# A change to a kernel

A Trainium2 kernel in raw Bass. Each change is traced through the code before it is run; then its result is given, and at the end why.

## The inputs

The reference program's inputs, by name, type and shape:

~~~text
x: float32 [3125, 256]
src: int32 [50000]
dst: int32 [50000]
edge_type_8: int32 [50000]
edge_weight: float32 [50000]
L0_gnn_weight: float32 [256, 256]
L0_gnn_attn_l: float32 [4, 64]
L0_gnn_attn_r: float32 [4, 64]
L0_ffn_W_fx: float32 [256, 512]
L0_ffn_b_fx: float32 [512]
L0_ffn_W_x: float32 [256, 512]
L0_ffn_b_x: float32 [512]
L0_ffn_W_slice: float32 [64, 64]
L0_ffn_b_slice: float32 [64]
L0_ffn_W_q: float32 [64, 64]
L0_ffn_W_k: float32 [64, 64]
L0_ffn_W_v: float32 [64, 64]
L0_ffn_W_out: float32 [512, 256]
L0_ffn_b_out: float32 [256]
L0_ffn_temperature: float32 [1, 8, 1, 1]
L1_gnn_W1: float32 [256, 128]
L1_gnn_b1: float32 [128]
L1_gnn_W2: float32 [128, 64]
L1_gnn_b2: float32 [64]
L1_gnn_W3: float32 [64, 128]
L1_gnn_b3: float32 [128]
L1_gnn_W4: float32 [128, 256]
L1_gnn_b4: float32 [256]
L1_ffn_gate_w: float32 [256, 16]
L1_ffn_gate_b: float32 [16]
L1_ffn_w1: float32 [16, 256, 512]
L1_ffn_b1: float32 [16, 512]
L1_ffn_w2: float32 [16, 512, 256]
L1_ffn_b2: float32 [16, 256]
L1_ffn_gamma: float32 [256]
L1_ffn_beta: float32 [256]
L2_gnn_ln6_g: float32 [256]
L2_gnn_ln6_b: float32 [256]
L2_gnn_W6: float32 [256, 256]
L2_gnn_b6: float32 [256]
L2_gnn_ln7_g: float32 [256]
L2_gnn_ln7_b: float32 [256]
L2_gnn_W7: float32 [256, 256]
L2_gnn_b7: float32 [256]
L2_gnn_Wp: float32 [256, 256]
L2_gnn_bp: float32 [256]
L2_ffn_sW1: float32 [256, 256]
L2_ffn_sb1: float32 [256]
L2_ffn_sW2: float32 [256, 128]
L2_ffn_sb2: float32 [128]
L2_ffn_sW3: float32 [128, 256]
L2_ffn_sb3: float32 [256]
L2_ffn_eW1: float32 [4, 256, 128]
L2_ffn_eb1: float32 [4, 128]
L2_ffn_eW2: float32 [4, 128, 64]
L2_ffn_eb2: float32 [4, 64]
L2_ffn_eW3: float32 [4, 64, 256]
L2_ffn_eb3: float32 [4, 256]
L2_ffn_gW: float32 [256, 4]
L2_ffn_gb: float32 [4]
L3_gnn_weight: float32 [8, 256, 256]
L3_gnn_bias: float32 [256]
L3_ffn_gate_w: float32 [256, 8]
L3_ffn_gate_b: float32 [8]
L3_ffn_w1: float32 [8, 256, 1024]
L3_ffn_b1: float32 [8, 1024]
L3_ffn_w2: float32 [8, 1024, 256]
L3_ffn_b2: float32 [8, 256]
~~~

## The kernel

This version passes the check below. Parts that the changes do not touch are left out, as marked.

~~~python
from contextlib import ExitStack, contextmanager
import concourse.bass as bass
from concourse import mybir
F32 = mybir.dt.float32
I32 = mybir.dt.int32
BF16 = mybir.dt.bfloat16
ALU = mybir.AluOpType
ACT = mybir.ActivationFunctionType
AX = mybir.AxisListType.X
N = 3125
T = 25
P = N // T
D = 256
K2 = D // 128
E = 50000
EC = E // 128
EREST = E - 128 * EC
U = 8
ET = -(-(EC + 1) // U) * U
R = 16
ST = -(-((E + T * 127) // 128) // R) * R
# ... lines 22 to 45 left out
    _, values = nc.values_load_multi_w_load_instructions(
        kmap[0:1, bass.ds(at, n)], engines=(engine,), min_val=0, max_val=keys - 1,
        skip_runtime_bounds_check_because="counting_sort makes keys of 0..keys-1")
    return values
@contextmanager
def stage(nc, g):
# ... lines 52 to 58 left out
    def leave(eng):
        eng.drain().then_inc(g.phase_done, 1)
        eng.wait_ge(g.phase_done, everyone)
    for engine in (g.block.sync, g.block.scalar, g.block.tensor, g.block.vector):
        engine(leave)
def bufs(nc, ctx, tag):
    def sb(name, shape, dt=F32):
        return ctx.enter_context(nc.sbuf_tensor(f"{tag}_{name}", shape, dt))
    def ps(name, shape, dt=F32):
        return ctx.enter_context(nc.psum_tensor(f"{tag}_{name}", shape, dt))
    def sem(name):
        return ctx.enter_context(nc.semaphore(f"{tag}_{name}"))
    return sb, ps, sem
def constants(nc, g):
    with ExitStack() as ctx:
        sb, ps, sem = bufs(nc, ctx, "const")
        filled, shaped = sem("filled"), sem("shaped")
        block = ctx.enter_context(stage(nc, g))
        @block.gpsimd
        def _(pool):
            pool.memset(g.ident[:, :], 0.0).then_inc(filled, 1)
            pool.memset(g.tri[:, :], 1.0).then_inc(filled, 1)
            pool.iota(g.iota[:, :], pattern=[[1, ST]], base=0, channel_multiplier=0,
# ... lines 82 to 86 left out
            pool.wait_ge(filled, 2)
# ... lines 88 to 90 left out
                               base=0, pattern=[[1, 128]], channel_multiplier=-1).then_inc(shaped, 1)
            pool.wait_ge(shaped, 2)
        @block.vector
        def _(dve):
# ... lines 95 to 108 stand in the diff
        self.nc, self.src, self.dst = nc, src, dst
        self.st = sb("st", [128, T, 6])
        self.mean, self.spread, self.var, self.std, self.rstd, self.shift = (
# ... lines 112 to 114 left out
    def start_dve(self, dve):
        nc, st, mean, spread, var = self.nc, self.st, self.mean, self.spread, self.var
        for t in range(T):
            nc.vector.bn_stats(st[0:P, t, :], self.src[0:P, t, :])
# ... lines 119 to 149 left out
def layer_norm(nc, g, tag, src, dst):
    with ExitStack() as ctx:
        sb, ps, sem = bufs(nc, ctx, tag)
        norm = Norm(nc, sb, sem, src, dst)
        block = ctx.enter_context(stage(nc, g))
        @block.vector
        def _(dve):
            norm.start_dve(dve)
            for t in range(norm.DVE_TILES):
                norm.tile_dve(t)
        @block.scalar
        def _(act):
            norm.start_act(act)
            for t in range(norm.DVE_TILES, T):
                norm.tile_act(t)
def linear(nc, g, tag, src, width, w_dram, bias_dram, nout, finish, prepare=None, turn=None, table=None,
# ... lines 166 to 169 left out
    with ExitStack() as ctx:
        sb, ps, sem = bufs(nc, ctx, tag)
# ... lines 172 to 179 left out
        w_loaded, b_loaded, c_loaded, prepared = (sem(m) for m in ("w_loaded", "b_loaded", "c_loaded", "prepared"))
        turned, turn_read, multiplied, put_away = (sem(m) for m in ("turned", "turn_read", "multiplied", "put_away"))
        stored = sem("stored")
        norm = Norm(nc, sb, sem, norm_of, src) if norm_of is not None else None
        block = ctx.enter_context(stage(nc, g))
        @block.sync
        def _(sp):
# ... lines 187 to 192 left out
            if not in_sbuf:
                sp.dma_start(w[0:rows], w_dram.rearrange("(k p) n -> p k n", p=rows)).then_inc(w_loaded, 16)
            if bias is not None:
                sp.dma_start(bias[:, :], bias_dram.partition_broadcast(128)).then_inc(b_loaded, 16)
# ... lines 197 to 204 left out
            for loads, loaded in ((column_loads, c_loaded), (not in_sbuf, w_loaded), (bias is not None, b_loaded)):
                if loads:
                    sp.wait_ge(loaded, 16 * loads)
# ... lines 208 to 267 left out
def counting_sort(nc, g, tag, key, p, keys, n, pos, hot, base=None, kmap=None, slots=0, tiles=None, beside=None, prepare=None):
    with ExitStack() as ctx:
        sb, ps, sem = bufs(nc, ctx, tag)
# ... lines 271 to 274 left out
        counted, summed, hot_made = sem("counted"), sem("summed"), sem("hot_made")
        block = ctx.enter_context(stage(nc, g))
# ... lines 277 to 317 left out
        def _(pool):
            if beside is not None:
                pool.wait_ge(hot_made, 1)
                beside(pool)
        @block.tensor
        def _(pe):
            pe.wait_ge(counted, 1)
            nc.tensor.matmul(pE[0:p, 0:keys], g.tri[0:p, 0:p], total[0:p], start=True, stop=True)
            nc.tensor.matmul(pC[0:p, 0:keys], g.ones[0:p, 0:p], total[0:p], start=True,
                             stop=True).then_inc(summed, 1)
# ... lines 328 to 343 left out
def add_windows(nc, g, e):
    @g.block.gpsimd
    def _(pool):
        for w in range(NW):
            add_window(nc, g, pool, w, e)
        pool.wait_ge(g.counts_added, 16 * (EC + 1))
# ... lines 350 to 360 left out
def cells_of_edges(nc, g, ctx, src, dst, eweight, x_dram, XS):
    sb, ps, sem = bufs(nc, ctx, "edges")
# ... lines 363 to 369 left out
    cleared, loaded, blank, striped, x_loaded = (sem(m) for m in ("cleared", "loaded", "blank", "striped", "x_loaded"))
    ids_ready, ids_turned, digits_made, digits_stored = (
        sem(m) for m in ("ids_ready", "ids_turned", "digits_made", "digits_stored"))
# ... lines 373 to 376 left out
        psb, pps, _ = bufs(nc, passing, "cells")
# ... lines 378 to 417 left out
            def _(act):
                act.wait_ge(striped, 1)
                act.wait_ge(loaded, 96)
                for j in range(T):
                    if j == FIRST_FILLS:
                        act.wait_ge(digits_stored, 16 * DIGITS)
                    act.dma_start(g.count_cells[j * 128:(j + 1) * 128, :],
                                  e.stripe[:, MIDDLE - j * P:MIDDLE - j * P + N]).then_inc(g.counts_filled, 16)
            @block.tensor
            def _(pe):
                pe.wait_ge(ids_ready, 1)
                for c in range(ET // NT):
                    last = nc.tensor.transpose(pturn[0:NT, c, :], g.cell_id[:, c * NT:(c + 1) * NT], g.ident[:, :])
                last.then_inc(ids_turned, 1)
# ... lines 432 to 510 left out
class Earlier:
    RING, SCORES, SAME, BEHIND = 4, 2, 4, 2
    def __init__(self, nc, g, e, ctx):
        sb, ps, sem = bufs(nc, ctx, "same")
        self.nc, self.g, self.e = nc, g, e
        self.same = sb("same", [128, self.SAME, WT * 128], BF16)
        self.found, self.first = sb("found", [128, ET]), sb("first", [128, WT])
# ... lines 518 to 522 left out
        self.loaded = [sem(f"loaded{j}") for j in range(self.RING)]
        self.copied, self.scored, self.compared, self.found_ready = (
            sem(m) for m in ("copied", "scored", "compared", "found_ready"))
        self.same_used, self.summed, self.sums_read = (sem(m) for m in ("same_used", "summed", "sums_read"))
    def load(self, sp):
# ... lines 528 to 559 left out
        last = nc.tensor.matmul(self.scores[:, k % self.SCORES, n:n + 128], self.ident[:, :], self.later[:, :],
                                start=False, stop=True)
# ... lines 562 to 571 left out
    def add(self, pe, k):
# ... lines 573 to 584 left out
        if a == WT - 1:
            nc.tensor.matmul(totals, self.nothing[:, :], self.nothing[:, 0:WT * PARTS], start=False,
                             stop=True).then_inc(self.summed, 1)
    def close(self, dve, w):
# ... lines 589 to 591 left out
        dve.wait_ge(self.summed, w + 1)
# ... lines 593 to 602 left out
def cells_and_degrees(nc, g, e):
    with ExitStack() as ctx:
        sb, ps, sem = bufs(nc, ctx, "deg")
# ... lines 606 to 613 left out
            def _(sp):
                same.load(sp)
# ... lines 616 to 643 left out
            def _(act):
                for k in range(ET):
                    same.compare(act, k)
# ... lines 647 to 668 left out
        with stage(nc, g) as block:
# ... lines 670 to 683 left out
            def _(act):
                act.wait_ge(d1, 1)
                nc.scalar.activation(g.dinv1[0:P], g.dinv1[0:P], ACT.Sqrt).then_inc(d2, 1)
                nc.scalar.activation(g.dinv2[0:P], g.dinv2[0:P], ACT.Sqrt).then_inc(d2, 1)
def add_weights(nc, g, first, last):
    rows = g.weight_cells.rearrange("r (c a) -> (r c) a", a=1)
# ... lines 690 to 696 stand in the diff
                                        in_=g.cell_weight[:, t:t + 1], in_offset=None, compute_op=ALU.add
                                        ).then_inc(g.weights_added, 16)
        if last == NW:
            pool.wait_ge(g.weights_added, 16 * (EC + 1))
def aggregate(nc, g, tag, acc, table, width, weighted=False, field=0, loads=()):
    QUAD, BANKS = 4, 8
    with ExitStack() as ctx:
        sb, ps, sem = bufs(nc, ctx, tag)
        idx = sb("idx", [128, ST], I32)
        got = sb("got", [128, R, width])
        hot = sb("hot", [128, R, P])
        pp = ps("pp", [128, BANKS, 512])
        staged, hot_ready, multiplied, added = sem("staged"), sem("hot_ready"), sem("multiplied"), sem("added")
        gathered = g.moved
        before = [g.count(j, 16 * (ST // R)) - 16 * (ST // R) for j in range(R)]
# ... lines 712 to 719 stand in the diff
            nc.scalar.copy(idx[:, :], g.slots[:, 0:ST, field]).then_inc(staged, 1)
        @block.gpsimd
        def _(pool):
            pool.wait_ge(staged, 1)
            for n in range(ST):
                j = n % R
                if n >= R and n % 2 == 0:
                    pool.wait_ge(multiplied, (n - R) // 2 + 1)
                pool.indirect_dma_start(out=got[:, j, :], out_offset=None, in_=table[:, :],
                                        in_offset=bass.IndirectOffsetOnAxis(ap=idx[:, n:n + 1], axis=0)
                                        ).then_inc(gathered[j], 16)
        @block.tensor
        def _(pe):
            for n in range(ST):
                j = n % R
                pe.wait_ge(gathered[j], 16 * (n // R + 1) + before[j])
# ... lines 736 to 740 left out
                if n % 2 == 1:
                    last.then_inc(multiplied, 1)
        def one_hots(n):
            m = min(QUAD, ST - n)
            nc.vector.tensor_tensor(hot[:, n % R:n % R + m, :], wide(g.iota[:, 0:P], 128, m, P),
                                    g.slots[:, n:n + m, 1:2].broadcast_to([128, m, P]), ALU.is_equal).then_inc(hot_ready, 1)
        @block.vector
        def _(dve):
            one_hots(0)
            one_hots(QUAD)
            for n in range(ST):
                if n % QUAD == 0:
                    keys = load_keys(nc, mybir.EngineType.DVE, g.kmap, n, QUAD, T)
                    if n + 2 * QUAD < ST:
                        if n >= 2 * QUAD:
                            dve.wait_ge(multiplied, (n - QUAD) // 2)
# ... lines 757 to 759 left out
                dve.wait_ge(multiplied, n // 2 + 1)
# ... lines 761 to 764 left out
def store(nc, g, tag, dram, src, width, done=None, value=16):
    with ExitStack() as ctx:
        stored = done or ctx.enter_context(nc.semaphore(f"{tag}_stored"))
        block = ctx.enter_context(stage(nc, g))
        @block.sync
        def _(sp):
            sp.dma_start(dram.rearrange("(p t) d -> p t d", p=P), src[0:P, :, 0:width]).then_inc(stored, 16)
            sp.wait_ge(stored, value)
def layer0_gnn(nc, g, a, e, XS):
    with ExitStack() as ctx:
        sb, ps, sem = bufs(nc, ctx, "l0g")
# ... lines 776 to 779 left out
        w_loaded = sem("w_loaded")
        cells_and_degrees(nc, g, e)
        with stage(nc, g) as block:
            @block.sync
            def _(sp):
                sp.dma_start(w[:, :, 0:D], a["L0_gnn_weight"].rearrange("(k p) n -> p k n", p=128)).then_inc(w_loaded, 16)
                sp.dma_start(att[:, 0, :], a["L0_gnn_attn_l"].rearrange("h d -> (h d)").partition_broadcast(128)).then_inc(w_loaded, 16)
                sp.dma_start(att[:, 1, :], a["L0_gnn_attn_r"].rearrange("h d -> (h d)").partition_broadcast(128)).then_inc(w_loaded, 16)
            @block.vector
            def _(dve):
                dve.wait_ge(w_loaded, 48)
                for k, out in ((0, wl[:, :, :]), (1, w[:, :, D:D + 4])):
                    nc.vector.tensor_tensor(turned_att[:, :, :], w[:, :, 0:D], wide(att[:, k, :], 128, K2, D), ALU.mult)
                    dve.drain()
                    nc.vector.tensor_reduce(out, turned_att[:, :, :].rearrange("p k (h d) -> p k h d", h=4), AX, ALU.add)
                    dve.drain()
                dve.wait_ge(e.gathered, e.all_gathered)
# ... lines 797 to 805 left out
        with stage(nc, g) as block:
            @block.vector
            def _(dve):
                dve.wait_ge(g.counts_filled, 16 * T)
                dve.wait_ge(g.weights_filled, 16 * T)
# ... lines 811 to 836 left out
            def _(act):
                act.wait_ge(centred, 1)
                nc.scalar.activation(AL[0:P], AL[0:P], ACT.Exp).then_inc(powers, 1)
HEADS, GROUPS = 8, 64
C4 = HEADS * GROUPS // 128
def layer0_ffn(nc, g, a):
    with ExitStack() as ctx:
        sb, ps, sem = bufs(nc, ctx, "f0")
# ... lines 845 to 855 left out
            loaded, spread, made = sem1("loaded"), sem1("spread"), sem1("made")
            block = sub.enter_context(stage(nc, g))
            @block.sync
            def _(sp):
                sp.dma_start(wxT[:, :, :], a["L0_ffn_W_x"].rearrange("(h c) d -> c h d", c=64)).then_inc(loaded, 16)
                sp.dma_start(wsl[:, :], a["L0_ffn_W_slice"]).then_inc(loaded, 16)
                with nc.allow_non_contiguous_dma("a few hundred values"):
                    sp.dma_start(bx[:, :], a["L0_ffn_b_x"].rearrange("(h c) -> c h", c=64)).then_inc(loaded, 16)
                sp.dma_start(bsl[:, :], a["L0_ffn_b_slice"].partition_broadcast(128)).then_inc(loaded, 16)
                sp.dma_start(temp[:, :], a["L0_ffn_temperature"].rearrange("a h b c -> (a h b c)").partition_broadcast(128)).then_inc(loaded, 16)
                sp.wait_ge(loaded, 80)
# ... lines 867 to 885 left out
            def _(pe):
                pe.wait_ge(loaded, 80)
                pe.wait_ge(spread, 1)
                for h in range(HEADS):
                    cols = slice(h * GROUPS, (h + 1) * GROUPS)
                    for k in range(K2):
                        nc.tensor.matmul(pw[:, k, cols], wxT[:, h, k * 128:(k + 1) * 128], wsl[:, :],
                                         start=True, stop=True)
                    last = nc.tensor.matmul(pb[:, cols], bxw[:, h, :], wsl[:, :], start=True, stop=True)
                last.then_inc(made, 1)
# ... lines 896 to 922 left out
            def _(act):
                for c in range(T // G):
                    sw, _ = group(c)
                    act.wait_ge(centred, c + 1)
                    nc.scalar.activation(sw, sw, ACT.Exp).then_inc(powers, 1)
# ... lines 928 to 937 left out
                def _(act):
                    for t in range(T):
                        if t >= G:
                            act.wait_ge(used, t - G + 1)
                        nc.scalar.copy(xs[0:P, t % G, :], SW[0:P, t, :]).then_inc(staged, 1)
# ... lines 943 to 957 left out
                def _(dve):
                    nc.vector.memset(xe[:, :, D:D + 1], 1.0)
                    for t in range(T):
                        if t >= G:
                            dve.wait_ge(used, t - G + 1)
                        nc.vector.tensor_copy(xe[0:P, t % G, 0:D], g.XN[0:P, t, :]).then_inc(staged_x, 1)
                    dve.wait_ge(opened, 1)
                    nc.vector.tensor_copy(S[:, :, :], pS[:, :, 0:D + 1])
# ... lines 966 to 974 left out
        sb, ps, sem = bufs(nc, ctx, "sa")
# ... lines 976 to 980 left out
        ST_ = sb("ST", [128, K2, HG])
# ... lines 982 to 985 left out
        loaded, pe_done, dve_done, act_done, moved = (sem(m) for m in ("loaded", "pe_done", "dve_done", "act_done", "moved"))
        block = ctx.enter_context(stage(nc, g))
# ... lines 988 to 1032 left out
        def _(act):
            act.wait_ge(dve_done, 5)
            nc.scalar.activation(att[:, :, :], att[:, :, :], ACT.Exp, scale=64 ** -0.5).then_inc(act_done, 1)
# ... lines 1036 to 1075 left out
def layer1_table(nc, g, a):
    Z128 = g.XN[:, :, 0:128]
    linear(nc, g, "g1a", g.XN, D, a["L1_gnn_W1"], None, 128, scaled(nc, Z128, g.dinv1), norm_of=g.X)
    with stage(nc, g) as block:
        @block.sync
        def _(sp):
            sp.dma_start(g.bins.rearrange("(p r) d -> p r d", p=128),
                         wide(g.zeros[:, 0:D], 128, g.bins.shape[0] // 128, D)).then_inc(g.cleared, 16)
# ... lines 1084 to 1087 left out
def layer1_gnn(nc, g, a, sort):
# ... lines 1089 to 1092 left out
    with ExitStack() as ctx:
        sb, ps, sem = bufs(nc, ctx, "g1")
# ... lines 1095 to 1097 left out
        b1, b2, b3, b4 = sb("b1", [128, 128]), sb("b2", [128, 64]), sb("b3", [128, 128]), sb("b4", [128, D])
# ... lines 1099 to 1102 left out
        loaded = [sem(f"loaded{j}") for j in range(BLOCKS)]
        sort.rooms(ctx)
        w_loaded, summed, acc_read, u_ready, turned, turn_read = (
            sem(m) for m in ("w_loaded", "summed", "acc_read", "u_ready", "turned", "turn_read"))
        made, made_read, third_ready, fourth_ready = (sem(m) for m in ("made", "made_read", "third_ready", "fourth_ready"))
        block = ctx.enter_context(stage(nc, g))
        @block.sync
        def _(sp):
            for out, name in ((w2, "W2"), (w3, "W3"), (w4, "W4")):
                sp.dma_start(out[:, :], a["L1_gnn_" + name]).then_inc(w_loaded, 16)
            for out, name in ((b1, "b1"), (b2, "b2"), (b3, "b3"), (b4, "b4")):
                sp.dma_start(out[:, :], a["L1_gnn_" + name].partition_broadcast(128)).then_inc(w_loaded, 16)
            for i in range(4 * T):
                if i == BLOCKS:
                    sort.load(sp, a)
                if i >= BLOCKS:
                    sp.wait_ge(summed, i - BLOCKS + 1)
# ... lines 1120 to 1124 left out
        def _(pe):
# ... lines 1126 to 1138 left out
            pe.wait_ge(w_loaded, 16 * 7)
            for p in range(4):
# ... lines 1141 to 1146 left out
                for j in range(T + 2):
                    if j < T:
# ... lines 1149 to 1155 left out
                        last.then_inc(summed, 1)
# ... lines 1157 to 1180 left out
        def _(dve):
            sort.clear(dve)
            dve.wait_ge(w_loaded, 16 * 7)
            for p in range(4):
                for j in range(T + 2):
                    if j < T:
# ... lines 1187 to 1190 left out
                        dve.wait_ge(summed, i + 1)
# ... lines 1192 to 1204 left out
                    if p >= 2 and j >= 2:
# ... lines 1206 to 1213 left out
                        else:
                            nc.vector.tensor_tensor(tmp2[0:P, :], psL[0:P, m % 2, 0:D], b4[0:P, :], ALU.add).then_inc(made_read, 1)
                            dve.drain()
                            nc.vector.tensor_tensor(g.X[0:P, j - 2, :], tmp2[0:P, :], g.X[0:P, j - 2, :], ALU.add)
                        dve.drain()
                    if j < T:
                        sort.step(dve, i)
                        dve.drain()
AT_ONCE = 8
class EdgeSort:
    TOTALS, OFFSETS, RANKS, ROWS = 2, 9, 12, 39
    def __init__(self, nc, g, ctx):
# ... lines 1226 to 1233 stand in the diff
        self.key, self.pos, self.pad, self.tmp, self.hot, self.run, self.one = (
            sb(m, [128, ET]) for m in ("key", "pos", "pad", "tmp", "hot", "run", "one"))
        self.each = sb("each", [128, 5, ET], BF16)
        self.tiles, self.padrow = sb("tiles", [1, ST]), sb("padrow", [128, 1])
# ... lines 1238 to 1240 left out
    def load(self, sp, a):
        g, loaded = self.g, self.loaded
        sp.wait_ge(self.cleared, 3)
        load_edges(self.nc, g, "sort", sp, self.raw, (a["src"], a["dst"], a["edge_type_8"]), loaded)
        weight = a["edge_weight"]
        sp.dma_start(self.tmp[:, 0:EC], weight[0:128 * EC].rearrange("(p t) -> p t", p=128)).then_inc(loaded, 16)
        sp.dma_start(self.tmp[0:EREST, EC:EC + 1], weight[128 * EC:E].rearrange("(p t) -> p t", t=1)).then_inc(loaded, 16)
        sp.wait_ge(self.blank, 1)
        sp.dma_start(g.slots_dram[0:128 * ST, :].rearrange("(p t) f -> p t f", p=128), g.slots[:, 0:ST, :]).then_inc(self.filled, 16)
    def clear(self, dve):
        nc, g = self.nc, self.g
        nc.vector.memset(self.raw[:, :, :], 0).then_inc(self.cleared, 1)
        nc.vector.memset(self.rec[:, :, :], 0.0).then_inc(self.cleared, 1)
        nc.vector.memset(self.tmp[:, :], 0.0).then_inc(self.cleared, 1)
# ... lines 1255 to 1260 left out
        nc.vector.memset(g.slots[:, :, 1], -1.0).then_inc(self.blank, 1)
# ... lines 1262 to 1264 left out
    def sums_of_totals(self, pe):
        nc, g = self.nc, self.g
        pe.wait_ge(self.counted, 1)
        nc.tensor.matmul(self.sums[:, 0, 0:T], g.tri[:, :], self.total[:, :], start=True, stop=True)
        nc.tensor.matmul(self.sums[:, 1, 0:T], g.ones[:, 0:128], self.total[:, :], start=True, stop=True).then_inc(self.summed, 1)
# ... lines 1270 to 1275 left out
    def step(self, dve, i):
# ... lines 1277 to 1296 left out
        if self.TOTALS <= i < self.TOTALS + 5:
# ... lines 1298 to 1300 left out
            if i == self.TOTALS + 4:
                dve.drain().then_inc(self.counted, 1)
            else:
                dve.drain()
        if i == self.OFFSETS:
            dve.wait_ge(self.summed, 1)
# ... lines 1307 to 1330 left out
        if i == self.ROWS:
# ... lines 1332 to 1347 left out
            nc.vector.tensor_copy(self.row[:, :], pos[:, :]).then_inc(self.placed, 1)
# ... lines 1349 to 1363 left out
def layer2_gnn(nc, g, a, sort):
    layer_norm(nc, g, "g2n", g.X, g.XN)
    with ExitStack() as ctx:
        sb, ps, sem = bufs(nc, ctx, "g2")
# ... lines 1368 to 1380 left out
        loaded = [sem(f"loaded{j}") for j in range(BLOCKS)]
        w_loaded, summed, acc_read, u_ready, turned, turn_read = (
            sem(m) for m in ("w_loaded", "summed", "acc_read", "u_ready", "turned", "turn_read"))
        made, made_read, var_ready, std_ready = (sem(m) for m in ("made", "made_read", "var_ready", "std_ready"))
        block = ctx.enter_context(stage(nc, g))
# ... lines 1386 to 1403 left out
        def _(pe):
# ... lines 1405 to 1421 left out
            pe.wait_ge(w_loaded, 16 * 7)
            for p in range(2):
                if p == 1:
                    pe.wait_ge(made_read, T)
                for j in range(T + 2):
                    if j < T:
# ... lines 1428 to 1434 left out
                        last.then_inc(summed, 1)
# ... lines 1436 to 1440 left out
        def _(act):
            act.wait_ge(w_loaded, 16 * 7)
# ... lines 1443 to 1465 left out
        def _(dve):
            dve.wait_ge(w_loaded, 16 * 7)
            for p in range(2):
                for j in range(T + 2):
                    if j < T:
                        i = p * T + j
                        x, to = g.XN[0:P, j, :], u[0:P, i % 2, :]
                        dve.wait_ge(summed, i + 1)
# ... lines 1474 to 1492 left out
                    if p == 1 and j >= 2:
# ... lines 1494 to 1497 left out
                        nc.vector.tensor_tensor(g.X[0:P, j - 2, :], tmp2[0:P, :], g.X[0:P, j - 2, :], ALU.add)
                        dve.drain()
def layer3_table(nc, g, a, sort):
    layer_norm(nc, g, "g3n", g.X, g.XN)
    NR = a["L3_gnn_weight"].shape[0]
    NC = NR * D // 512
    with ExitStack() as ctx:
        sb, ps, sem = bufs(nc, ctx, "g3")
# ... lines 1506 to 1509 left out
        w_loaded, b_loaded, staged, turned, turn_read = (sem(m) for m in ("w_loaded", "b_loaded", "staged", "turned", "turn_read"))
        multiplied, put_away, turn = sem("multiplied"), sem("put_away"), sem("turn")
        stored = [sem(f"stored{j}") for j in range(G)]
        relations = g.relations.rearrange("(p t r) d -> t p (r d)", r=NR, p=P)
        block = ctx.enter_context(stage(nc, g))
        @block.sync
        def _(sp):
# ... lines 1517 to 1522 stand in the diff
                    for lo, hi in STRIPS:
                        sp.dma_start(relations[bass.ds(i * G + j, 1), lo:hi].rearrange("a p n -> p (a n)"),
# ... lines 1525 to 1533 stand in the diff
            pe.wait_ge(w_loaded, 16 * K2)
            with pe.Fori(0, T // G) as i:
                for j in range(G):
                    pe.wait_ge(staged, i * G + j + 1)
# ... lines 1538 to 1542 left out
                for j in range(G):
                    pe.wait_ge(turn_read, i * G + j + 3)
                    for c in range(NC):
# ... lines 1546 to 1550 left out
                        last.then_inc(multiplied, 1)
        @block.scalar
        def _(act):
            act.sem_inc(turned, G)
            act.sem_inc(turn_read, 2)
            with act.Fori(0, T // G) as i:
                for j in range(G):
                    act.wait_ge(turned, i * G + j + 1)
                    nc.scalar.copy(xs[0:P, j, :], row(g.XN, i * G + j)).then_inc(staged, 1)
                for j in range(G):
                    act.wait_ge(turned, i * G + j + 1 + G)
                    nc.scalar.copy(xT[:, j, :, :], psT[:, j % 3, 0:K2 * P].rearrange("p (k r) -> p k r", k=K2)).then_inc(turn_read, 1)
        @block.vector
        def _(dve):
# ... lines 1565 to 1567 left out
            dve.wait_ge(b_loaded, 16)
            nc.vector.tensor_tensor(g.X[0:P], g.X[0:P], wide(bias[0:P, :], P, T, D), ALU.add)
            with dve.Fori(0, T // G) as i:
                for j in range(G):
                    dve.wait_ge(stored[j], (i + 1) * 32)
                    for c in range(NC):
                        dve.wait_ge(multiplied, (i * G + j) * NC + c + 1)
                        nc.vector.tensor_copy(ys[0:P, j, c * 512:(c + 1) * 512], psO[0:P, c, :]).then_inc(put_away, 1)
def route(nc, g, tag, logits, n, first, softmax_first=False, hot=None, weight=None):
    with ExitStack() as ctx:
        sb, ps, sem = bufs(nc, ctx, tag)
# ... lines 1579 to 1582 left out
        block = ctx.enter_context(stage(nc, g))
# ... lines 1584 to 1620 left out
        def _(act):
            if softmax_first:
                act.wait_ge(centred, 1)
                nc.scalar.activation(L, L, ACT.Exp).then_inc(powers, 1)
            act.wait_ge(centred, 2 if softmax_first else 1)
            nc.scalar.activation(weight[0:P, :, 1], weight[0:P, :, 1], ACT.Exp).then_inc(powers, 1)
# ... lines 1627 to 1629 left out
    linear(nc, g, tag, g.XN, D, w, b, n, put, norm_of=g.X, more_loads=more_loads)
def layer1_ffn(nc, g, a):
    NE, _, F = a["L1_ffn_w1"].shape
    KF = F // 128
    SLOTS = (2 * N + NE * 127) // 128
    AHEAD = 4
    assert SLOTS % AHEAD == 0
    with ExitStack() as ctx:
        sb, ps, sem = bufs(nc, ctx, "f1")
# ... lines 1639 to 1642 left out
        b1, b1_loaded = sb("b1", [128, NE, KF]), sem("b1_loaded")
        def load_experts(sp):
            with nc.allow_non_contiguous_dma("a bias per column of the hidden layer"):
                sp.dma_start(b1[:, :, :], a["L1_ffn_b1"].rearrange("e (f p) -> p e f", p=128)).then_inc(b1_loaded, 16)
# ... lines 1647 to 1652 left out
        with ExitStack() as sub:
# ... lines 1654 to 1661 left out
            placed, kept = sem1("placed"), sem1("kept")
            scattered, done = g.moved[0], g.count(0, 32 * T)
            block = sub.enter_context(stage(nc, g))
            @block.sync
            def _(sp):
                for lo, hi in STRIPS:
                    sp.dma_start(g.table256.rearrange("(p t) d -> p t d", p=P)[lo:hi], g.XN[lo:hi]).then_inc(kept, 16)
                sp.wait_ge(kept, 32)
            @block.vector
            def _(dve):
                nc.vector.tensor_copy(posi[:, :], posf[:, :]).then_inc(placed, 1)
                nc.vector.tensor_scalar(posf[:, :], posf[:, :], float(128 * SLOTS - 1), None, ALU.min)
                dve.drain()
                nc.vector.tensor_copy(posg[:, :], posf[:, :])
            add_weights(nc, g, 0, EARLY_WINDOWS)
            @block.gpsimd
            def _(pool):
                pool.wait_ge(g.cleared, 16)
                pool.wait_ge(placed, 1)
                for t in range(T):
                    for k in range(2):
                        pool.indirect_dma_start(out=g.bins[:, :],
                                                out_offset=bass.IndirectOffsetOnAxis(ap=posi[:, 2 * t + k:2 * t + k + 1], axis=0),
                                                in_=g.XN[:, t, :], in_offset=None).then_inc(scattered, 16)
            add_weights(nc, g, EARLY_WINDOWS, NW)
        with ExitStack() as sub:
# ... lines 1688 to 1699 left out
            x_loaded, b_loaded, w1_loaded = ([sem1(f"{m}{j}") for j in range(AHEAD)] for m in ("x_loaded", "b_loaded", "w1_loaded"))
# ... lines 1701 to 1795 left out
            def _(dve):
                dve.sem_inc(y_put, 2)
                with dve.Fori(0, BODIES) as i:
                    for j in range(AHEAD):
                        n = AHEAD * i + j
                        dve.wait_ge(b_loaded[j], (i + 1) * 16)
                        dve.wait_ge(stored[j % 2], (2 * i + j // 2 + 1) * 16)
                        dve.wait_ge(y_made, n + 1)
                        nc.vector.tensor_tensor(ys[:, j % 2, :], pY[:, j % 2, 0:D], b[:, j, :], ALU.add).then_inc(y_put, 1)
        with ExitStack() as sub:
            sb1, ps1, sem1 = bufs(nc, sub, "f1y")
            Y = [g.w2[:, k * T * D:(k + 1) * T * D].rearrange("p (t d) -> p t d", t=T) for k in range(2)]
            C = T // G
            gathered, done = g.moved[0:C], [g.count(c, 32 * G) for c in range(C)]
            results_stored = 4 * g.phase
# ... lines 1811 to 1814 left out
                def _(sp):
                    sp.dma_start(beta[:, :], a["L1_ffn_beta"].partition_broadcast(128)).then_inc(loaded, 16)
                    sp.dma_start(gamma[:, :], a["L1_ffn_gamma"].partition_broadcast(128)).then_inc(loaded, 16)
                    for lo, hi in STRIPS:
                        sp.dma_start(g.XN[lo:hi], g.table256.rearrange("(p t) d -> p t d", p=P)[lo:hi]).then_inc(reloaded, 16)
                @block.gpsimd
                def _(pool):
                    pool.wait_ge(g.phase_done, results_stored)
                    for t in range(T):
                        for k in range(2):
                            pool.indirect_dma_start(out=Y[k][:, t, :], out_offset=None, in_=g.results[:, :],
                                                    in_offset=bass.IndirectOffsetOnAxis(ap=posg[:, 2 * t + k:2 * t + k + 1], axis=0)
                                                    ).then_inc(gathered[t // G], 16)
# ... lines 1828 to 1843 left out
                def _(dve):
                    nc.vector.tensor_tensor(Y[0][0:P], Y[0][0:P], wide(gamma[0:P, :], P, T, D), ALU.mult)
                    dve.drain()
                    nc.vector.tensor_tensor(g.X[0:P], g.X[0:P], Y[0][0:P], ALU.add)
def layer2_ffn(nc, g, a):
    NE, _, H1 = a["L2_ffn_eW1"].shape
    H2 = a["L2_ffn_eW2"].shape[2]
    with ExitStack() as ctx:
        sb, ps, sem = bufs(nc, ctx, "f2")
# ... lines 1853 to 1858 left out
        loaded = sem("loaded")
# ... lines 1860 to 1881 left out
            def _(dve):
                nc.vector.tensor_tensor(hot[0:P], hot[0:P], weight[0:P].rearrange("p t (k a) -> p t k a", a=1)
                                        .broadcast_to([P, T, 2, NE]), ALU.mult)
                dve.drain()
                nc.vector.tensor_tensor(coef[0:P], hot[0:P, :, 0, :], hot[0:P, :, 1, :], ALU.add)
# ... lines 1887 to 1896 left out
        block = ctx.enter_context(stage(nc, g))
# ... lines 1898 to 1958 left out
        def _(dve):
# ... lines 1960 to 1963 left out
            with dve.Fori(0, T // G) as i:
                for j in range(G):
                    n = i * G + j
                    for q in range(NE + 1):
# ... lines 1968 to 1973 left out
                        else:
                            last = nc.vector.scalar_tensor_tensor(
                                out=acc[0:P, :] if q < NE else row(g.X, n), in0=part, scalar=row(coef, n, q - 1, q),
# ... lines 1977 to 1979 left out
def layer3_ffn(nc, g, a):
    NE, _, F = a["L3_ffn_w1"].shape
    KF = F // 128
    C = -(-(5 * N) // (4 * NE))
    CS = 4
    with ExitStack() as ctx:
        sb, ps, sem = bufs(nc, ctx, "f3")
# ... lines 1987 to 1991 left out
        b1, b2 = sb("b1", [128, NE, KF]), sb("b2", [128, 2, D])
        b_loaded, loaded = sem("b_loaded"), [sem(f"loaded{j}") for j in range(2)]
        def load_expert(sp, ex, j):
# ... lines 1995 to 2008 stand in the diff
            L = logits[0:P]
            @block.vector
            def _(dve):
# ... lines 2012 to 2026 left out
            def _(act):
                act.wait_ge(centred, 1)
                nc.scalar.activation(L, L, ACT.Exp).then_inc(powers, 1)
        with ExitStack() as sub:
# ... lines 2031 to 2033 left out
            placed = sem1("placed")
            scattered, done = g.moved[0], g.count(0, 16 * T)
            block = sub.enter_context(stage(nc, g))
            @block.vector
            def _(dve):
# ... lines 2039 to 2055 left out
                nc.vector.tensor_tensor(to[0:P], pos[0:P], away[0:P], ALU.add).then_inc(placed, 1)
            @block.gpsimd
            def _(pool):
                pool.wait_ge(placed, 1)
                for t in range(T):
# ... lines 2061 to 2067 stand in the diff
            hT, ys = sb1("hT", [128, KF, CS * 128]), sb1("ys", [128, 2, CS, D])
            pT, pH, pY = (ps1(m, [128, 2, 512]) for m in ("pT", "pH", "pY"))
            stored = [sem1(f"stored{j}") for j in range(2)]
            x_turned, x_read, h_made, h_read, y_made, y_put, used = (
                sem1(m) for m in ("x_turned", "x_read", "h_made", "h_read", "y_made", "y_put", "used"))
            bins = g.bins[0:NE * CS * 128, :].rearrange("(e s p) d -> e p s d", p=128, s=CS)
            results = g.results[0:NE * CS * 128, :].rearrange("(e s p) d -> e p s d", p=128, s=CS)
            block = sub.enter_context(stage(nc, g))
            @block.sync
# ... lines 2077 to 2082 stand in the diff
                    for j in range(2):
                        sp.wait_ge(used, 2 * i + j + 1)
                        load_rows(bass.ds(2 * i + j + 2, 1), j)
                        load_expert(sp, bass.ds(2 * i + j + 2, 1), j)
# ... lines 2087 to 2111 left out
            def _(act):
                act.wait_ge(b_loaded, 16 * NE)
                act.sem_inc(h_read, 2)
                with act.Fori(0, NE // 2) as i:
                    for j in range(2):
# ... lines 2117 to 2120 left out
                        for f in range(KF):
                            act.wait_ge(h_made, n * KF + f + 1)
                            nc.scalar.activation(hT[:, f, :], pH[:, f % 2, :], ACT.Relu,
                                                 bias=row(b1, n, f, f + 1, p=128)).then_inc(h_read, 1)
                        act.wait_ge(y_put, (n + 1) * CS + 2)
                        act.dma_start(results[bass.ds(n, 1)].rearrange("a p s d -> p (a s) d"), ys[:, j, :, :]).then_inc(stored[j], 16)
# ... lines 2127 to 2141 left out
        with ExitStack() as sub:
            sb1, ps1, sem1 = bufs(nc, sub, "f3y")
            Y, flag, const = sb1("Y", [128, T, D]), sb1("flag", [128, T, D], I32), sb1("const", [128, 3])
            GROUPED = T // G
# ... lines 2146 to 2151 stand in the diff
                for c in range(GROUPED):
                    sp.wait_ge(finished, c + 1)
                    for lo, hi in STRIPS:
                        sp.dma_start(result[lo:hi, c * G:(c + 1) * G, :], g.X[lo:hi, c * G:(c + 1) * G, :]).then_inc(stored, 16)
# ... lines 2156 to 2161 stand in the diff
                                            ).then_inc(gathered[t // G], 16)
            @block.vector
            def _(dve):
                for k, value in enumerate((0.0, 1e4, -1e4)):
                    nc.vector.memset(const[:, k:k + 1], value)
                largest = 3.4028234663852886e38
                for c in range(GROUPED):
                    dve.wait_ge(gathered[c], done[c])
                    tiles = slice(c * G, (c + 1) * G)
                    y, f, x = Y[0:P, tiles], flag[0:P, tiles], g.X[0:P, tiles]
# ... lines 2172 to 2183 left out
def build(nc, a, out):
    with ExitStack() as ctx:
        def sb(name, shape, dt=F32):
            return ctx.enter_context(nc.sbuf_tensor(name, shape, dt))
# ... lines 2188 to 2190 left out
        g.X = sb("X", [128, T, D])
# ... lines 2192 to 2198 left out
        g.kmap = sb("kmap", [1, ST], I32)
        g.dinv1 = sb("dinv1", [128, T])
        g.dinv2 = sb("dinv2", [128, T])
        asb, _, _ = bufs(nc, ctx, "added")
        g.cell_row, g.cell_weight = asb("row", [128, ET], I32), asb("weight", [128, ET])
        cells = ExitStack()
        csb, _, _ = bufs(nc, cells, "cells")
        g.cell_id, g.cell_off, g.cell_count, g.trash = (csb(m, [128, ET]) for m in ("id", "off", "count", "trash"))
        g.count_cells = dram("count_cells", (T * 128, N))
        g.weight_cells = dram("weight_cells", (T * 128, N))
        g.digits_dram = dram("digits_dram", (DIGITS, ET, 128), BF16)
        g.slots_dram = dram("slots_dram", (128 * (ST + ET - EC), 4))
        g.table256 = dram("table256", (N, D))
        g.relations = dram("relations", (8 * N, D))
        g.bins = dram("bins", (68 * 128, D))
        g.results = dram("results", (64 * 128, D))
        g.moved = [ctx.enter_context(nc.semaphore(f"moved{j}")) for j in range(R)]
        sent = [0] * R
        def count(j, n):
            sent[j] += n
# ... lines 2219 to 2263 stand in the diff
    import concourse.bacc as bacc
    from concourse.bass_utils import run_bass_kernel_spmd as run
    nc = bacc.Bacc("TRN2", target_bir_lowering=False, num_devices=1)
# ... lines 2267 to 2276 left out
~~~

## The check

Each version is built for the chip and then run in the instruction-level simulator with its race detector on. The run must end, and the outputs must be finite and agree with the reference within bounds. A version can fail by a data race, a semaphore race, a deadlock, NaN or inf, wrong values, a read of memory that it has not written, or a refusal by the build. The simulator fills memory that was never written with NaN and refuses most reads of bytes that still belong to an earlier tile.

## Change 1, to the kernel above

~~~diff
--- before.py
+++ after.py
@@ -95,14 +95,20 @@
             nc.vector.memset(g.ones[:, :], 1.0)
             nc.vector.memset(g.zeros[:, :], 0.0)
             nc.vector.memset(g.XN[96:128, :, :], 0.0)
-def clear_semaphores(nc):
+def clear_semaphores(nc, g, wait=None):
     free = sorted(nc.free_semaphores)
-    with nc.Block() as block:
-        @block.gpsimd
-        def _(pool):
+    with stage(nc, g) as block:
+        @block.sync
+        def _(sp):
+            if wait is not None:
+                wait(sp)
             for first in (s for s in free if s - 1 not in free):
                 last = next(s for s in range(first, free[-1] + 1) if s + 1 not in free)
-                pool.sem_clear(range(first, last + 1))
+                sp.sem_clear(range(first, last + 1))
+    cleared = 4 * g.phase
+    @g.block.gpsimd
+    def _(pool):
+        pool.wait_ge(g.phase_done, cleared)
 class Norm:
     DVE_TILES = T // 2 + 1
     def __init__(self, nc, sb, sem, src, dst):
@@ -690,7 +696,9 @@
     @g.block.gpsimd
     def _(pool):
         for w in range(first, last):
-            if w:
+            if w == 0:
+                pool.wait_ge(g.weights_filled, 16 * T)
+            else:
                 pool.wait_ge(g.weights_added, 16 * WT * w)
             for t in range(w * WT, min((w + 1) * WT, EC + 1)):
                 pool.indirect_dma_start(out=rows, out_offset=bass.IndirectOffsetOnAxis(ap=g.cell_row[:, t:t + 1], axis=0),
@@ -712,8 +720,7 @@
         block = ctx.enter_context(stage(nc, g))
         @block.sync
         def _(sp):
-            for k, load in enumerate(loads):
-                sp.wait_ge(multiplied, ST * (2 * k + 1) // (2 * len(loads)))
+            for load in loads:
                 load(sp)
         @block.scalar
         def _(act):
@@ -1226,8 +1233,9 @@
         sb, ps, sem = bufs(nc, ctx, "sort")
         self.nc, self.g = nc, g
         self.rec, self.row = sb("rec", [128, ET, 4]), sb("row", [128, ET], I32)
-        self.cleared, self.loaded, self.blank, self.filled, self.counted, self.summed, self.placed, self.scattered = (
-            sem(m) for m in ("cleared", "loaded", "blank", "filled", "counted", "summed", "placed", "scattered"))
+        self.cleared, self.loaded, self.blank, self.filled, self.counted, self.summed, self.placed = (
+            sem(m) for m in ("cleared", "loaded", "blank", "filled", "counted", "summed", "placed"))
+        self.scattered = g.scattered
     def rooms(self, sub):
         sb, ps, _ = bufs(self.nc, sub, "sort")
         self.raw = sb("raw", [128, 3, ET], I32)
@@ -1517,6 +1525,9 @@
             for k in range(K2):
                 sp.dma_start(w[:, k, :, :], a["L3_gnn_weight"][:, k * 128:(k + 1) * 128, :].rearrange("r p n -> p r n")).then_inc(w_loaded, 16)
             sp.dma_start(bias[:, :], a["L3_gnn_bias"].partition_broadcast(128)).then_inc(b_loaded, 16)
+            sp.wait_ge(sort.scattered, 16 * ET)
+            sp.dma_start(g.slots[:, 0:ST, :], g.slots_dram[0:128 * ST, :].rearrange(
+                "(p t) f -> p t f", p=128)).then_inc(g.slots_back, 16)
             with sp.Fori(0, T // G) as i:
                 for j in range(G):
                     sp.wait_ge(put_away, (i * G + j + 2) * NC)
@@ -1525,9 +1536,6 @@
                                      ys[lo:hi, j, :]).then_inc(stored[j], 16)
             for j in range(G):
                 sp.wait_ge(stored[j], 32 * (T // G + 1))
-            sp.wait_ge(sort.scattered, 16 * ET)
-            sp.dma_start(g.slots[:, 0:ST, :], g.slots_dram[0:128 * ST, :].rearrange(
-                "(p t) f -> p t f", p=128)).then_inc(g.slots_back, 16)
             sp.wait_ge(g.slots_back, 16)
         @block.tensor
         def _(pe):
@@ -1995,14 +2003,14 @@
             sp.dma_start(w1[:, j, :, :], a["L3_ffn_w1"][ex].rearrange("a (k p) n -> p (a k) n", p=128)).then_inc(loaded[j], 16)
             sp.dma_start(w2[:, j, :, :], a["L3_ffn_w2"][ex].rearrange("a (k p) n -> p (a k) n", p=128)).then_inc(loaded[j], 16)
             sp.dma_start(b2[:, j, :], a["L3_ffn_b2"][ex, :].rearrange("a n -> (a n)").partition_broadcast(128)).then_inc(loaded[j], 16)
-        with stage(nc, g) as block:
-            @block.sync
-            def _(sp):
-                with nc.allow_non_contiguous_dma("the biases, once"):
-                    for e in range(NE):
-                        sp.dma_start(b1[:, e, :], a["L3_ffn_b1"][e].rearrange("(k p) -> p k", p=128)).then_inc(b_loaded, 16)
-                for j in range(2):
-                    load_expert(sp, bass.ds(j, 1), j)
+        def load_first(sp):
+            with nc.allow_non_contiguous_dma("the biases, once"):
+                for e in range(NE):
+                    sp.dma_start(b1[:, e, :], a["L3_ffn_b1"][e].rearrange("(k p) -> p k", p=128)).then_inc(b_loaded, 16)
+            for j in range(2):
+                load_expert(sp, bass.ds(j, 1), j)
+        aggregate(nc, g, "g3g", g.X, g.relations, D, field=3, loads=[load_first])
+        clear_semaphores(nc, g)
         gate(nc, g, "f3g", a["L3_ffn_gate_w"], a["L3_ffn_gate_b"], NE, logits)
         centred, powers = sem("centred"), sem("powers")
         with stage(nc, g) as block:
@@ -2061,7 +2069,6 @@
                     pool.indirect_dma_start(out=g.bins[:, :],
                                             out_offset=bass.IndirectOffsetOnAxis(ap=to[:, t:t + 1], axis=0),
                                             in_=g.XN[:, t, :], in_offset=None).then_inc(scattered, 16)
-                pool.wait_ge(scattered, done)
         with ExitStack() as sub:
             sb1, ps1, sem1 = bufs(nc, sub, "f3e")
             xs, xT = sb1("xs", [128, 2, CS, D]), sb1("xT", [128, K2, CS * 128])
@@ -2077,6 +2084,7 @@
             def _(sp):
                 def load_rows(ex, j):
                     sp.dma_start(xs[:, j, :, :], bins[ex].rearrange("a p s d -> p (a s) d")).then_inc(loaded[j], 16)
+                sp.wait_ge(scattered, done)
                 for j in range(2):
                     load_rows(bass.ds(j, 1), j)
                 with sp.Fori(0, NE // 2 - 1) as i:
@@ -2146,6 +2154,7 @@
             gathered, done = g.moved[0:GROUPED], [g.count(c, 16 * G) for c in range(GROUPED)]
             finished, stored = sem1("finished"), sem1("stored")
             result = g.out.rearrange("(p t) d -> p t d", p=P)
+            results_stored = 4 * g.phase
             block = sub.enter_context(stage(nc, g))
             @block.sync
             def _(sp):
@@ -2156,6 +2165,7 @@
                 sp.wait_ge(stored, 32 * GROUPED)
             @block.gpsimd
             def _(pool):
+                pool.wait_ge(g.phase_done, results_stored)
                 for t in range(T):
                     pool.indirect_dma_start(out=Y[:, t, :], out_offset=None, in_=g.results[:, :],
                                             in_offset=bass.IndirectOffsetOnAxis(ap=back[:, t:t + 1], axis=0)
@@ -2219,45 +2229,39 @@
             return sent[j]
         g.count = count
         g.block, g.phase = None, 0
-        g.cleared, g.w_loaded, g.slots_back = (
-            ctx.enter_context(nc.semaphore(m)) for m in ("cleared", "w_loaded", "slots_back"))
+        g.cleared, g.w_loaded, g.slots_back, g.scattered = (
+            ctx.enter_context(nc.semaphore(m)) for m in ("cleared", "w_loaded", "slots_back", "scattered"))
         g.counts_filled, g.weights_filled, g.cells_ready, g.counts_added, g.weights_added = (
             ctx.enter_context(nc.semaphore(m))
             for m in ("counts_filled", "weights_filled", "cells_ready", "counts_added", "weights_added"))
         g.phase_done = ctx.enter_context(nc.semaphore("phase_done"))
         constants(nc, g)
-        with nc.Block() as block:
-            g.block = block
-            with ExitStack() as early:
-                XS = early.enter_context(nc.sbuf_tensor("XS", [128, T, D], F32))
-                edges = cells_of_edges(nc, g, early, a["src"], a["dst"], a["edge_weight"], a["x"], XS)
-                add_windows(nc, g, edges)
-                layer0_gnn(nc, g, a, edges, XS)
-            layer0_ffn(nc, g, a)
-            layer1_table(nc, g, a)
-        clear_semaphores(nc)
+        g.block = ctx.enter_context(nc.Block())
+        with ExitStack() as early:
+            XS = early.enter_context(nc.sbuf_tensor("XS", [128, T, D], F32))
+            edges = cells_of_edges(nc, g, early, a["src"], a["dst"], a["edge_weight"], a["x"], XS)
+            add_windows(nc, g, edges)
+            layer0_gnn(nc, g, a, edges, XS)
+        layer0_ffn(nc, g, a)
+        layer1_table(nc, g, a)
+        clear_semaphores(nc, g, lambda sp: sp.wait_ge(g.counts_added, 16 * (EC + 1)))
         g.out = out
         cells.close()
-        g.slots = sb("slots", [128, ST + R // 2, 4])
-        with ExitStack() as keep:
-            sort = EdgeSort(nc, g, keep)
-            with nc.Block() as block:
-                g.block = block
+        with ExitStack() as sorted_edges:
+            g.slots = sorted_edges.enter_context(nc.sbuf_tensor("slots", [128, ST + R // 2, 4], F32))
+            with ExitStack() as keep:
+                sort = EdgeSort(nc, g, keep)
                 layer1_gnn(nc, g, a, sort)
                 with ExitStack() as early:
                     NE, _, F = a["L1_ffn_w1"].shape
                     g.w2 = early.enter_context(nc.sbuf_tensor("w2", [128, NE * F // 128 * D], F32))
                     layer1_ffn(nc, g, a)
-            clear_semaphores(nc)
-            g.block = keep.enter_context(nc.Block())
-            layer2_gnn(nc, g, a, sort)
-            layer2_ffn(nc, g, a)
-            layer3_table(nc, g, a, sort)
-        g.block = None
-        clear_semaphores(nc)
-        aggregate(nc, g, "g3g", g.X, g.relations, D, field=3)
-        clear_semaphores(nc)
-        layer3_ffn(nc, g, a)
+                clear_semaphores(nc, g)
+                layer2_gnn(nc, g, a, sort)
+                layer2_ffn(nc, g, a)
+                layer3_table(nc, g, a, sort)
+            clear_semaphores(nc, g)
+            layer3_ffn(nc, g, a)
 TURNED = ("L0_ffn_W_x", "L2_gnn_W6", "L2_gnn_W7", "L2_gnn_Wp", "L3_gnn_weight")
 def kernel(**inputs):
     import numpy as np
~~~

### Trace

1. Diff, in order.
 - `clear_semaphores` moves from a Pool block of its own to `sp` inside a `stage`, with an optional `wait`, then `pool.wait_ge(g.phase_done, cleared)`.
 - `add_weights` window 0 waits on `g.weights_filled`.
 - `aggregate` runs `loads` with no `multiplied` wait.
 - `sort.scattered` becomes `g.scattered`.
 - `layer3_table` loads `g.slots` before its loop.
 - `layer3_ffn` wraps its first loads in `load_first` and calls `aggregate` and the clear itself.
 - Pool's `scattered` wait moves to `sp`; the last gathers wait on `phase_done`.
 - `build` uses one Block throughout; `slots` gets an outer stack.

2. Clear against the four stage engines. Each stage ends with `eng.drain().then_inc(g.phase_done, 1)` and `eng.wait_ge(g.phase_done, everyone)`, so `sp` reaches `sem_clear` only after sync, scalar, tensor and vector have left the stage before. The same tail after the clear keeps them off the cleared numbers until `sp` has drained. `phase_done` is entered in `ctx`, so it is not in `nc.free_semaphores`. The computation of `everyone` is left out; `results_stored = 4 * g.phase` in `layer1_ffn` already uses the same scale.

3. Pool is not among those four. Could it still be waiting on a freed semaphore when `sp` clears it?
 - First clear: `sp` waits `g.counts_added` at 16*391 = 6256. The last window's DMAs come after every earlier Pool wait in the queue, so 6256 implies those waits are past. Pool's closing wait is on a held semaphore.
 - Second clear: the `f1y` gathers come after `placed`, both `add_weights` calls and the scatter into `g.bins` in Pool's order. The gathers increment `g.moved`, whose totals in `done` are there for the stage to wait on; the consuming lines, 1828 to 1843, are left out, but Y is used by `dve` in the stage.
 - Third clear: sort's `placed` and `filled` become free. Pool's scatters follow its use of them, and `sp.wait_ge(sort.scattered, 16 * ET)` covers all 392, one stage before.
 - Fourth clear: Pool's last `multiplied` wait is n = 414, (414-16)//2+1 = 200. The gathers behind it are waited on by PE through `gathered[j]`, 26 rounds per j. PE then leaves the stage.
 Each chain runs Pool wait, DMA, semaphore, engine, clear, with a barrier ahead of the clear in all but the first.

4. After a clear, can Pool run ahead onto a reused number? `pool.wait_ge(g.phase_done, cleared)` is placed with `cleared = 4 * g.phase` after the stage has closed, and stands before later Pool code. The value counts the clearing stage itself, so `sp` has drained. Closed by that line.

5. Clearing with increments in flight. `load_first` leaves DMAs on `b_loaded` and `loaded[j]` running when the clear inside `layer3_ffn` runs. Both are created in `layer3_ffn`'s own `ctx` and are still held, hence absent from `free`. They were taken after the third clear, so they start at 0. `g.scattered`, `slots_back` and `moved` are held by `ctx`. Not touched.

6. Legality of `sp.sem_clear`. The Trainium skill gives the SyncEngine barriers and semaphore operations; it does not name this call's engines. No printed line forbids it, which leaves a small residue.

7. `add_weights`, w = 0: `g.weights_filled` reaches 16*25 = 400, which `layer0_gnn`'s DVE already waits for. Pool meets it before the first weight DMA; `cell_row` and `cell_weight`, written before the first clear, are behind the phase wait. For w = 1 the old `16 * WT * w` wait stays. No cycle, since the fills belong to layer 0.

8. `cells.close()` follows the first clear. `slots` and layer 1 buffers may take the bytes of `cell_off`, `cell_count` and the rest. Count windows read from them; `counts_added` at 6256 was awaited by `sp` before the barrier, and a full DMA count means all data moved. The four engines and Pool are thus ordered after it.

9. `layer3_table`: is `g.slots` overwritten too early? Its earlier users are `self.filled`'s DMA and layer 1 code. Scattering into `slots_dram` needs the filled table first; the Pool lines for that are left out and unchanged. `sort.scattered >= 6272` rests on Pool scatters queued back in `layer2_gnn`, which need nothing from layer 3, so `sp` cannot stall its own loop for ever. `sp.wait_ge(g.slots_back, 16)` still closes the stage, so `aggregate` sees the loaded slots.

10. `aggregate` inside `layer3_ffn`. `relations` stores are waited for at 32*(T//G+1) per j, counting the priming part not fully shown. Then barrier, clear, act's `staged`, Pool's gather. `before[j]` is 16*26 less than the new running count and `moved` is never cleared, so the thresholds agree. With `loads=[load_first]`, the DMAs write `b1`, `w1`, `w2`, `b2`, allocated beneath `idx`, `got`, `hot`; their former owners ended at the barrier. The removed `multiplied` waits were pacing only: the load's targets are disjoint from the aggregate's.

11. Space. `idx` is 416*4 = 1664 B, `got` 16384 B, `hot` 8000 B: about 26 KB beside the FFN's weights. The later expert sub puts `xs`, `xT`, `hT`, `ys` there, with `xs`, `xT` and `ys` already 8192 + 4096 + 8192 B; `f3y` puts two 25600 B tiles. Aggregate's share is smaller than that last one. `pp` takes all 8 banks (16 KiB); an outer PSUM tensor in lines 1987 to 1991 would conflict, but the printed PSUM tiles there are in `sub`.

12. Removed `pool.wait_ge(scattered, done)`. The stage now ends while scatters may read `to` and `g.XN`. The next sub may reuse the bytes of this one, though `to` is allocated outside it. `xs` is written by `load_rows`, after `sp.wait_ge(scattered, done)`; `xT`, `hT` and `ys` descend from `xs` through `loaded[j]` and the PE. Reading `bins` is behind the same wait. `done` is still the enclosing function's value at build time: it is rebound in `f3y` only after this callback has been traced, if callbacks are traced on decoration as the decorator style elsewhere has it; `layer1_ffn` rebinds the same name under the same pattern.

13. `f3y` gathers: `results_stored = 4 * g.phase` is taken before the new stage, so it means that the expert stage is over. That Pool wait protects both `results` and the reused bytes of `Y`. The expert stage's final `stored` waits are in left-out lines, and `layer1_ffn` uses the same construction. `back` is written in the earlier stage and so ordered too.

14. End of kernel: `sp.wait_ge(stored, 32 * GROUPED)` stays, and the Block, entered in `ctx` after `phase_done`, exits first. `slots` outlives `aggregate` through `sorted_edges`.

15. Weighing. No certain fault was found. The riskiest access is the scatter still reading `to` while the next sub opens, closed by `sp.wait_ge(scattered, done)` ahead of `load_rows`. Next is Pool against the clears, closed by the chains of step 3 and by the phase wait. What remains is a semaphore race through unseen Pool code, or `sem_clear` on sync. The forecast is a pass.

Verdict before the run: it passes the check (chance of passing: 75 in 100).

### Result

The version passed the check. It also gave the right result on a Trainium2 chip.

## Why change 1 passed

A near version deadlocked:

~~~text
DeadlockException: Deadlock detected!
simulate(): machine quiescent with 5 timeline(s) still parked — deadlock:
  The program has branches, so an instruction said to be still to come may never run.
  Core 0: PL is stuck at I-26201 (DMACopy, kernel.py:735): it waits for descriptor-ring space: Sem243 is 0 and must be >= 6272.
  Core 0: PE is stuck at I-27650 (EventSemaphore, just before kernel.py:747): moved12 (Sem112) is 48 and must be >= 64. PL I-26201 (DMACopy, kernel.py:735) would add 16, but PL is stuck at it; 22 more instructions would add to it.
[cut]
~~~

From that version to this one:

~~~diff
--- before.py
+++ after.py
@@ -1234,6 +1234,7 @@
         self.nc, self.g = nc, g
         self.rec, self.row = sb("rec", [128, ET, 4]), sb("row", [128, ET], I32)
-        self.cleared, self.loaded, self.blank, self.filled, self.counted, self.summed, self.placed, self.scattered = (
-            sem(m) for m in ("cleared", "loaded", "blank", "filled", "counted", "summed", "placed", "scattered"))
+        self.cleared, self.loaded, self.blank, self.filled, self.counted, self.summed, self.placed = (
+            sem(m) for m in ("cleared", "loaded", "blank", "filled", "counted", "summed", "placed"))
+        self.scattered = g.scattered
     def rooms(self, sub):
         sb, ps, _ = bufs(self.nc, sub, "sort")
@@ -2229,6 +2230,6 @@
         g.count = count
         g.block, g.phase = None, 0
-        g.cleared, g.w_loaded, g.slots_back = (
-            ctx.enter_context(nc.semaphore(m)) for m in ("cleared", "w_loaded", "slots_back"))
+        g.cleared, g.w_loaded, g.slots_back, g.scattered = (
+            ctx.enter_context(nc.semaphore(m)) for m in ("cleared", "w_loaded", "slots_back", "scattered"))
         g.counts_filled, g.weights_filled, g.cells_ready, g.counts_added, g.weights_added = (
             ctx.enter_context(nc.semaphore(m))
~~~

The place most easily broken is the clear after `layer3_table`. In the near version `scattered` is made by `sem(m)` in `EdgeSort`, so it lives in `keep`. `keep` closes just before `clear_semaphores(nc, g)`, the number is in `nc.free_semaphores`, and `sp.sem_clear` zeroes it.

The message then shows Pool parked at I-26201, waiting "for descriptor-ring space: Sem243 is 0 and must be >= 6272". With ET = 392, 16*392 = 6272, the full count of the sort's scatters. Sem243 is thus very likely `scattered`, though the message does not name it.

The stuck gather is n = 60 of `aggregate`: 60 % 16 = 12, and three rounds had given `moved12` its 48. PE needs 64, and 26 - 4 = 22 more gathers would add to `moved12` after the stuck one, as printed.

In this version `self.scattered = g.scattered`, entered in `ctx`, is never free and keeps its 6272.

The deciding rule is read from the message together with the two versions' difference: a later Pool DMA may need ring space whose release is judged by an older DMA's semaphore reaching its value, even if a wait saw that value earlier. The Trainium skill places the software descriptor rings in an SBUF carveout. The near version on a chip: not run.

The trace in hindsight. Step 5 decided it: "`g.scattered`, `slots_back` and `moved` are held by `ctx`. Not touched." That is the line that keeps the version right, but the trace gave only in-flight increments and Pool's waits as reasons; descriptor-ring space was never considered, and step 15 named the `to` scatter as the riskiest.

6256, 6272, 200, 26 rounds, 1664, 16384 and 8000 recount correctly.

The pass settles step 6's doubt about `sem_clear` on sync, and the chip's right result agrees. Steps 3 (second clear), 7, 8, 9 and 13 rested partly on left-out lines.

To carry over. When a change clears semaphores in bulk between phases of one program, check every semaphore that earlier Pool DMAs increment: later Pool DMAs may still need its count for descriptor-ring space, even after all explicit waits on it have passed.
